# A change to a kernel

A Trainium2 kernel in raw Bass. Each change is traced through the code before it is run; then its result is given, and at the end why.

## The inputs

The reference program's inputs, by name, type and shape:

~~~text
x: float32 [32, 128, 128]
ctx_1024: float32 [32, 77, 128]
g_xattn: float32 [1]
g_ffn: float32 [1]
L0_xattn_w_q: float32 [128, 128]
L0_xattn_w_k: float32 [128, 128]
L0_xattn_w_v: float32 [128, 128]
L0_xattn_w_o: float32 [128, 128]
L0_ffn_sW1: float32 [1, 128, 512]
L0_ffn_sb1: float32 [1, 512]
L0_ffn_sW2: float32 [1, 512, 128]
L0_ffn_sb2: float32 [1, 128]
L0_ffn_rW1: float32 [15, 128, 256]
L0_ffn_rb1: float32 [15, 256]
L0_ffn_rW2: float32 [15, 256, 128]
L0_ffn_rb2: float32 [15, 128]
L0_ffn_gW: float32 [128, 15]
L0_ffn_gb: float32 [15]
~~~

## The kernel

This version passes the check below. Parts that the changes do not touch are left out, as marked.

~~~python
import math
from contextlib import ExitStack
import concourse.bass as bass
from concourse import mybir
P = 128
F32 = mybir.dt.float32
F32R = mybir.dt.float32r
ALU = mybir.AluOpType
ACT = mybir.ActivationFunctionType
AX = mybir.AxisListType
EPS = 1e-5
def flamingo_kernel(nc, x, ctxT, g_xattn, g_ffn, wqT, wkT, wvT, woT, w_chunks, b1_cols, b2_rows,
                    gW, gb, ident, head_of_row, gate_rows, rev_idx, out):
    B, S, D = x.shape
    KP = ctxT.shape[1] // B
    KV = KP - 1
    H, DK = 16, 8
    HQ = P // DK // 4
    GB = 4
    NG = B // GB
    GT = GB * S
    E = gW.shape[1]
    NCH = w_chunks.shape[2]
    CR, CS = 2, 4
    AHEAD = 3
    ROUTE = 25
    assert NCH == CS + E * CR
    SCALE = float(DK) ** -0.5
    BODY = 2 * GB
    LEAD = 3
    HG = H // HQ
    KS = 3 * HQ * DK
    HH = H // 2
    VB = HH * (P + DK) + P // 2
    NF = 4
    PIECES = ((0, None, None), (1, None, 2), (None, None, None), (3, None, None))
    PARTS = (((0, 1), (), (2, 3)), ((), (), (4,)), ((5, 6), (7,), ()), ((), (), ()))
    GR = HQ * DK
    with ExitStack() as ctx:
        def sb(name, shape, dt=F32):
            return ctx.enter_context(nc.sbuf_tensor(name, shape, dt))
        def sem(name):
            return ctx.enter_context(nc.semaphore(name))
# ... lines 44 to 51 left out
        gb_bc = sb("gb_bc", [P, E])
        ident_sb = sb("ident_sb", [P, P])
        head_mask = sb("head_mask", [P, HQ])
        gate_pick = sb("gate_pick", [P, E + 1])
# ... lines 56 to 66 left out
        xnT = sb("xnT", [P, GT])
        q_stack = sb("q_stack", [P, 2, HG, GT], F32R)
        k_stack = sb("k_stack", [P, HG, GB * KP])
        k_heads = sb("k_heads", [P, 2, HG, HQ, GB * KP], F32R)
        max_cols = sb("max_cols", [P, 2, HG, KS + HQ], F32R)
        ident_r = sb("ident_r", [P, P], F32R)
        v_all = sb("v_all", [P, 2, GT])
        v_den = sb("v_den", [P, 2, 2, VB])
# ... lines 75 to 85 left out
        top, total, inverse, place = (sb(n, [P, GB]) for n in ("top", "total", "inverse", "place"))
        gated_g = sb("gated_g", [P, 2, GB, E + 1])
        gatesT = sb("gatesT", [P, 2, GT], F32R)
        lgT = xnT[0:E, :]
        w_hi = k_heads[:].rearrange("p u g h k -> p (u g h k)")[:, 0:2 * NCH * P].rearrange("p (m c f) -> p m c f", m=2, c=NCH)
# ... lines 91 to 99 left out
        psum = ctx.enter_context(nc.psum_tensor("psum", [P, 8, 512], F32))
# ... lines 101 to 106 left out
        passed = sem("passed")
        w_in = sem("w_in")
        x_in = sem("x_in")
        moe_in = sem("moe_in")
        zeroed = sem("zeroed")
        fill_zeroed = sem("fill_zeroed")
        tanh_done = sem("tanh_done")
# ... lines 114 to 120 left out
        v_den_ready = sem("v_den_ready")
        id_ready = sem("id_ready")
        s_done = sem("s_done")
        max_done = sem("max_done")
# ... lines 125 to 148 left out
        b2_split = sem("b2_split")
        gates_fill = sem("gates_fill")
        x2T_done = sem("x2T_done")
        x2_hi_ready = sem("x2_hi_ready")
# ... lines 153 to 169 left out
        def walk(eng, slot):
            for o in range(LEAD):
                slot(0, o)
            with eng.Fori(0, NG // 2 - 1) as i:
                for o in range(LEAD, LEAD + BODY):
                    slot(i, o)
            for o in range(LEAD, LEAD + BODY):
                slot(NG // 2 - 1, o)
        def front_bank(g, j):
            return psum[:, 5 + j % 3, :] if isinstance(g, int) and g == 0 else f_ps
        def prep_bank(i, o, bank):
            return 5 if isinstance(i, int) and i * 2 + o == 0 else bank
        def below(i, o, limit):
            return not isinstance(i, int) or i * BODY + o < limit
        def walk_groups(eng, group):
            group(0, 0)
            with eng.Fori(0, NG // 2 - 1) as i:
                for o in (1, 2):
                    group(i, o)
            group(NG // 2 - 1, 1)
        @block.sync
        def _(sp):
            def load_group(i, u):
                g = i * 2 + u
                sp.wait_ge(x_in, g * 32)
                sp.sem_inc(passed, 1)
                if not isinstance(i, int) or i > 0:
                    sp.wait_ge(front_out, (i * 2 + (u - 1)) * NF)
                    sp.sem_inc(passed, 1)
                sp.dma_start(x_all[:, bass.ds(g * GB, GB), :],
                             x[bass.ds(g * GB, GB), :, :].rearrange("b t d -> t b d")).then_inc(x_in, 16)
                sp.dma_start(ctx_buf[:, u, :], ctxT[:, bass.ds(g * (GB * KP), GB * KP)]).then_inc(x_in, 16)
            load_group(0, 0)
            for dst, src in ((w_kT, wkT), (ident_sb, ident), (w_qT, wqT), (w_vT, wvT), (head_mask, head_of_row), (w_oT, woT)):
                sp.dma_start(dst[:], src).then_inc(w_in, 16)
            load_group(0, 1)
            sp.wait_ge(fill_zeroed, 2)
            for dst, src in ((gates[:, 0:1], g_xattn.rearrange("(a b) -> a b", a=1).partition_broadcast(P)),
                             (gates[:, 1:2], g_ffn.rearrange("(a b) -> a b", a=1).partition_broadcast(P)),
                             (gb_bc[:], gb.rearrange("(a e) -> a e", a=1).partition_broadcast(P)),
                             (rev_sb[:], rev_idx), (gw_sb[:], gW), (gate_pick[:], gate_rows),
                             (b2[0:E + 1, :], b2_rows), (b2[32:32 + E + 1, :], b2_rows), (b1c[:], b1_cols)):
                sp.dma_start(dst, src).then_inc(moe_in, 16)
            with sp.Fori(1, NG // 2) as i:
                for u in range(2):
                    load_group(i, u)
            sp.wait_ge(k_heads_ready, NG)
            sp.wait_ge(v_den_ready, B)
            def load_weights(i, r):
                p = i * 4 + r
                if not isinstance(i, int) or i > 0:
                    sp.wait_ge(w_split, (i * 4 + (r - 3)) * 2)
                    sp.sem_inc(passed, 1)
                sp.dma_start(w_raw[r], w_chunks[:, :, bass.ds(p * 2, 2), :]).then_inc(w_raw_in[r], 16)
            for r in range(4):
                load_weights(0, r)
            with sp.Fori(1, NCH // 8) as i:
                for r in range(4):
                    load_weights(i, r)
            load_weights(NCH // 8, 0)
            def group(i, o):
                j = i * 2 + o
                sp.wait_ge(y_ready, j + 1)
                sp.sem_inc(passed, 1)
                sp.dma_start(out[bass.ds(j * GB, GB), :, :].rearrange("b t d -> t b d"),
                             out_buf[:, o % 2, :].rearrange("p (b d) -> p b d", b=GB)).then_inc(y_out, 16)
                sp.wait_ge(y_out, (j + 1) * 16)
                sp.sem_inc(out_free, 1)
            sp.sem_inc(out_free, 2)
            walk_groups(sp, group)
        @block.gpsimd
        def _(pool):
            pool.memset(half_pow[:], -0.5)
            pool.memset(euler[:], math.e)
            pool.memset(max_cols[:].bitcast(F32), 0.0)
            pool.memset(probs[:], 0.0)
            pool.memset(k_stack[:], -1.0).then_inc(zeroed, 1)
            def rstd(g):
                pool.wait_ge(ln1_var, g + 1)
                nc.gpsimd.tensor_tensor(rstd1[:], var1[:], half_pow[:, 0:GB], ALU.pow).then_inc(ln1_rstd, 1)
            def expand_k(g, u):
                pool.wait_ge(front_out, g * NF + 1)
                pool.sem_inc(passed, 1)
                for hh in range(HQ):
                    ins = nc.gpsimd.tensor_scalar(k_heads[:, u, :, hh, :], k_stack[:], head_mask[:, hh:hh + 1], 1.0, ALU.mult, ALU.mult)
                ins.then_inc(k_heads_ready, 1)
            def place_v(i, o):
                n = i * BODY + o
                u, b = o // GB % 2, o % GB
                pool.wait_ge(front_out, (i * 2 + (o // GB + 1)) * NF)
                pool.sem_inc(passed, 1)
                if o >= 2:
                    pool.wait_ge(av_done, n * 2 - 2)
                    pool.sem_inc(passed, 1)
                for p in range(2):
                    dst = v_den[0:KV, o % 2, p, p * 64:p * 64 + HH * (P + DK)].rearrange("k (h c) -> k h c", h=HH)[:, :, 0:DK]
                    src = v_all[0:KV, u, b * P + p * 64:b * P + p * 64 + 64].rearrange("k (h c) -> k h c", h=HH)
                    ins = nc.gpsimd.tensor_copy(dst, src)
                ins.then_inc(v_den_ready, 1)
            pool.wait_ge(zeroed, 1)
            rstd(0)
            pool.memset(v_den[:], 0.0).then_inc(zeroed, 1)
            pool.wait_ge(zeroed, 2)
            for r in range(2):
                for p in range(2):
                    ones = v_den[:, r, p, (1 - p) * 64:(1 - p) * 64 + HH * (P + DK)].rearrange("k (h c) -> k h c", h=HH)[:, :, 0:DK]
                    ins = pool.memset(ones, 1.0)
            ins.then_inc(zeroed, 1)
            pool.wait_ge(zeroed, 3)
            pool.wait_ge(w_in, 6 * 16)
            expand_k(0, 0)
            rstd(1)
            def slot(i, o):
                if below(i, o, B):
                    place_v(i, o)
                if o % GB == 1 and below(i, o, B - GB):
                    expand_k(i * 2 + o // GB + 1, (o // GB + 1) % 2)
                if o % GB == 3 and below(i, o, B - 2 * GB):
                    rstd(i * 2 + o // GB + 2)
            walk(pool, slot)
            def rstd2_of(k, cols):
                pool.wait_ge(ln2_var, k + 1)
                nc.gpsimd.tensor_tensor(rstd2[:, cols], var2[:, cols], half_pow[:, cols], ALU.pow).then_inc(ln2_rstd, 1)
            rstd2_of(0, slice(0, GB))
            pool.wait_ge(st_done, B * HG)
            for p in range(NCH // 2):
                if p == 4:
                    rstd2_of(1, slice(GB, B - GB))
                    rstd2_of(2, slice(B - GB, B))
                chunks = slice(p * 2, p * 2 + 2)
                pool.wait_ge(w_raw_in[p % 4], (p // 4 + 1) * 16)
                nc.gpsimd.tensor_scalar(w_hi[:, :, chunks, :], w_raw[p % 4], 1.0, 1.0, ALU.mult, ALU.mult).then_inc(w_split, 1)
                pool.wait_ge(w_split, p * 2 + 1)
                nc.gpsimd.tensor_tensor(w_lo[:, :, chunks, :], w_raw[p % 4], w_hi[:, :, chunks, :].bitcast(F32), ALU.subtract).then_inc(w_split, 1)
            def group(i, o):
                j = i * 2 + o
                if not isinstance(j, int) or j < NG - 1:
                    pool.wait_ge(route_step, (j + 1) * ROUTE + 3)
                    pool.sem_inc(passed, 1)
                    nc.gpsimd.tensor_tensor(weights[:], euler[:], logits[:], ALU.pow).then_inc(soft_exp, 1)
            walk_groups(pool, group)
        @block.scalar
        def _(act):
            def leading(i, gi, unit):
                g = i * 2 + gi
                u = gi % 2
                j, hg = unit // HG * 2, unit % HG
                src = front_bank(g, j)[hg * GR:(hg + 1) * GR]
                if hg == 0:
                    act.wait_ge(front_done, g * NF + (j + 1))
                for r in (1, 0) if j == 0 else (2, 0):
                    if j == 0:
                        ins = nc.scalar.activation(k_stack[r * GR:(r + 1) * GR, hg, :].bitcast(F32R), src[:, 0:GB * KP], ACT.Copy)
                    else:
                        ins = nc.scalar.activation(q_stack[r * GR:(r + 1) * GR, u, hg, :], src, ACT.Copy)
                ins.then_inc(front_hi, 1)
            def denominators(i, o):
                n = i * BODY + o
                act.wait_ge(av_done, n * 2 + 2)
                if o >= 1:
                    act.wait_ge(rden_done, n)
                lower, upper = o_ps[o % 2]
                nc.scalar.activation(den[0:64, :], lower[64:128, :], ACT.Copy)
                nc.scalar.activation(den[64:128, :], upper[0:64, :], ACT.Copy).then_inc(den_out, 1)
            act.wait_ge(zeroed, 1)
            for unit in range(2 * HG):
                leading(0, 0, unit)
            act.wait_ge(moe_in, 9 * 16)
            nc.scalar.activation(tanh_g[:], gates[:], ACT.Tanh).then_inc(tanh_done, 1)
            act.wait_ge(fill_zeroed, 2)
            def max_rows(i, o):
                u, b = o // GB % 2, o % GB
                act.wait_ge(mT_done, i * BODY + (o + 1))
                nc.scalar.activation(q_stack[KS:KS + HQ, u, :, b * S:(b + 1) * S],
                                     m_ps[KS:KS + HQ, :].rearrange("r (g s) -> r g s", g=HG), ACT.Copy).then_inc(m_ready, 1)
            def x2_leading(i, o):
                act.wait_ge(x2T_done, i * 2 + (o + 1))
                nc.scalar.activation(x2_hi[:, o % 2, :], psum[:, prep_bank(i, o, 6), :], ACT.Copy).then_inc(x2_hi_ready, 1)
            def exps(i, o, g):
                n = i * BODY + o
                act.wait_ge(st_done, n * 4 + (g + 1))
                if g == 0 and o >= 2:
                    act.wait_ge(av_done, n * 2 - 2)
                nc.scalar.activation(probs[0:KV, o % 2, g * 512:(g + 1) * 512], st_ps[g % 2][0:KV, :],
                                     ACT.Exp, scale=SCALE).then_inc(exp_done, 1)
            def slot(i, o):
                parts = PARTS[o % GB] if below(i, o, B - GB) else ((), (), ())
                if o >= 2 and below(i, o, B + 2):
                    denominators(i, o - 2)
                if below(i, o, B):
                    exps(i, o, 0)
                    exps(i, o, 1)
                for unit in parts[0]:
                    leading(i, o // GB + 1, unit)
                if below(i, o, B):
                    exps(i, o, 2)
                    exps(i, o, 3)
                for unit in parts[1]:
                    leading(i, o // GB + 1, unit)
                if below(i, o + 1, B):
                    max_rows(i, o + 1)
                for unit in parts[2]:
                    leading(i, o // GB + 1, unit)
                if not below(i, o, B + 1):
                    if i * BODY + o == B + 1:
                        x2_leading(0, 0)
            max_rows(0, 0)
            walk(act, slot)
            def logits_turned_out(i, o):
                act.wait_ge(lgT_done, i * 2 + (o + 1))
                nc.scalar.activation(lgT, psum[0:E, prep_bank(i, o, 7), :], ACT.Copy).then_inc(lgT_out, 1)
            def exp_logits(i, o):
                act.wait_ge(route_step, (i * 2 + o) * ROUTE + 3)
                nc.scalar.activation(weights[:], logits[:], ACT.Exp).then_inc(soft_exp, 1)
            def gelu(i, o, c):
                m = (i * 2 + o) * NCH + c
                act.wait_ge(l1_done, m + 1)
                if c < CS:
                    dst = hid_gated[(2 * o + c) % 4]
                    if isinstance(m, int) and m < 4:
                        act.wait_ge(av_done, B * 2)
                    else:
                        act.wait_ge(h_lo_ready, m - 3)
                else:
                    dst = hid[:, c % 2, :]
                    before = (i * 2 + o) * (NCH - CS) + (c - CS - 1)
                    if not isinstance(before, int) or before > 0:
                        act.wait_ge(h_gated, before)
                nc.scalar.activation(dst, psum[:, c % 2, :], ACT.Gelu, bias=b1c[:, c:c + 1]).then_inc(gelu_done, 1)
            def leading_h(i, o, c):
                m = (i * 2 + o) * NCH + c
                if c < CS:
                    act.wait_ge(gelu_done, m + 1)
                else:
                    act.wait_ge(h_gated, (i * 2 + o) * (NCH - CS) + (c - CS + 1))
                if not isinstance(m, int) or m >= 4:
                    act.wait_ge(l2_done, m - 3)
                nc.scalar.activation(h_hi[:, (2 * o + c) % 4, :], hid_gated[(2 * o + c) % 4], ACT.Copy).then_inc(h_hi_ready, 1)
            def gate_leading(i, o):
                act.wait_ge(gT_done, i * 2 + (o + 1))
                nc.scalar.activation(gatesT[0:E + 1, o % 2, :], psum[0:E + 1, prep_bank(i, o, 7), :], ACT.Copy).then_inc(gT_hi, 1)
            def group(i, o):
                last = isinstance(i, int) and i * 2 + o == NG - 1
                for c in range(NCH):
                    if c + 1 < NCH:
                        gelu(i, o, c + 1)
                    elif not last:
                        gelu(i, o + 1, 0)
                    leading_h(i, o, c)
                    if not last:
                        if c == 3:
                            x2_leading(i, o + 1)
                        if c == 7:
                            logits_turned_out(i, o + 1)
                        if c == 31:
                            gate_leading(i, o + 1)
                    if isinstance(i, int) and i * 2 + o == 0 and c == 2:
                        gate_leading(0, 0)
            logits_turned_out(0, 0)
            exp_logits(0, 0)
            gelu(0, 0, 0)
            walk_groups(act, group)
        @block.vector
        def _(dve):
            def front_copy(i, gi, j):
                g = i * 2 + gi
                ps = front_bank(g, j)
                dve.wait_ge(front_done, g * NF + (j + 1))
                if j == 1:
                    nc.vector.tensor_copy(xnT[:], ps).then_inc(front_out, 1)
                else:
                    nc.vector.tensor_copy(v_all[0:KV, gi % 2, :], ps[0:KV, :]).then_inc(front_out, 1)
            def trailing(i, gi, unit):
                g = i * 2 + gi
                u = gi % 2
                j, hg = unit // HG * 2, unit % HG
                src = front_bank(g, j)[hg * GR:(hg + 1) * GR]
                dve.wait_ge(front_hi, g * (2 * HG) + (unit + 1))
                if j == 0:
                    ins = nc.vector.tensor_tensor(k_stack[2 * GR:3 * GR, hg, :].bitcast(F32R), src[:, 0:GB * KP],
                                                  k_stack[0:GR, hg, :], ALU.subtract)
                else:
                    ins = nc.vector.tensor_tensor(q_stack[GR:2 * GR, u, hg, :], src,
                                                  q_stack[0:GR, u, hg, :].bitcast(F32), ALU.subtract)
                if hg == HG - 1:
                    ins.then_inc(front_out, 1)
            def ln1_stats(i, gi):
                g = i * 2 + gi
                dve.wait_ge(x_in, (g + 1) * 32)
                dve.sem_inc(passed, 1)
                for b in range(GB):
                    ins = nc.vector.bn_stats(stats[:, b, :], x_all[:, bass.ds(g * GB + b, 1), :].rearrange("p a d -> p (a d)"))
                ins.then_inc(stats1_done, 1)
                dve.wait_ge(stats1_done, g + 1)
                dve.sem_inc(passed, 1)
                for b in range(GB):
                    ins = nc.vector.bn_aggr(mv1[:, b, :], stats[:, b, :])
                ins.then_inc(mv1_done, 1)
                dve.wait_ge(mv1_done, g + 1)
                nc.vector.tensor_scalar(var1[:], mv1[:, :, 1:2].rearrange("p b a -> p (b a)"), EPS, None, ALU.add).then_inc(ln1_var, 1)
            def ln1_apply(i, gi):
                g = i * 2 + gi
                dve.wait_ge(ln1_rstd, g + 1)
                for b in range(GB):
                    ins = nc.vector.tensor_scalar(xn[:, b, :], x_all[:, bass.ds(g * GB + b, 1), :].rearrange("p a d -> p (a d)"),
                                                  mv1[:, b, 0:1], rstd1[:, b:b + 1], ALU.subtract, ALU.mult)
                ins.then_inc(xn_ready, 1)
            nc.vector.memset(q_stack[KS:P, :, :, :].bitcast(F32), 0.0).then_inc(fill_zeroed, 1)
            ln1_stats(0, 0)
            dve.wait_ge(w_in, 6 * 16)
            nc.vector.tensor_copy(ident_r[:], ident_sb[:]).then_inc(id_ready, 1)
            ln1_apply(0, 0)
            nc.vector.memset(b2[:], 0.0).then_inc(fill_zeroed, 1)
            nc.vector.memset(gatesT[:].bitcast(F32), 0.0).then_inc(gates_fill, 1)
            nc.vector.memset(gated_g[:], 1.0).then_inc(gates_fill, 1)
            dve.wait_ge(zeroed, 2)
            for unit in range(HG):
                trailing(0, 0, unit)
            front_copy(0, 0, 1)
            for unit in range(HG, 2 * HG):
                trailing(0, 0, unit)
            front_copy(0, 0, 3)
            ln1_stats(0, 1)
            def maxima(i, o, g):
                n = i * BODY + o
                if o >= 2 and g == 0:
                    dve.wait_ge(mT_done, n - 1)
                dve.wait_ge(s_done, n * 4 + (g + 1))
                nc.vector.tensor_reduce(max_cols[:, o % 2, g, KS:KS + HQ],
                                        s_ps[g % 2][:, 0:HQ * KP].rearrange("q (h k) -> q h k", h=HQ), AX.X, ALU.max).then_inc(max_done, 1)
            def tile(n):
                return x_all[:, bass.ds(n, 1), :].rearrange("p a d -> p (a d)")
            def residual(i, o):
                n = i * BODY + o
                dve.wait_ge(wo_done, n + 1)
                nc.vector.scalar_tensor_tensor(tile(n), y_ps, tanh_g[:, 0:1], tile(n), ALU.mult, ALU.add).then_inc(x1_done, 1)
            def residual_stats(i, o):
                n = i * BODY + o
                dve.wait_ge(x1_done, n + 1)
                dve.sem_inc(passed, 1)
                nc.vector.bn_stats(stats2[:, bass.ds(n, 1), :].rearrange("p a d -> p (a d)"), tile(n)).then_inc(stats2_done, 1)
            def invert(i, o):
                dve.wait_ge(den_out, i * BODY + (o + 1))
                nc.vector.reciprocal(r_den[:], den[:]).then_inc(rden_done, 1)
            def normalise(i, o):
                n = i * BODY + o
                lower, upper = o_ps[o % 2]
                dve.wait_ge(rden_done, n + 1)
                if o >= 2:
                    dve.wait_ge(wo_done, n - 1)
                nc.vector.tensor_tensor(onT[0:64, o % 2, :], lower[0:64, :], r_den[0:64, :], ALU.mult)
                nc.vector.tensor_tensor(onT[64:128, o % 2, :], upper[64:128, :], r_den[64:128, :], ALU.mult).then_inc(on_ready, 1)
            for g in range(HG):
                maxima(0, 0, g)
            dve.wait_ge(tanh_done, 1)
            def split_small():
                dve.wait_ge(moe_in, 9 * 16)
                nc.vector.tensor_copy(gate_pick_r[:], gate_pick[:])
                nc.vector.tensor_copy(gw_parts[:, 0, :], gw_sb[:]).then_inc(b2_split, 1)
                nc.vector.tensor_copy(b2_parts[:, 0, :], b2[:]).then_inc(b2_split, 1)
                dve.wait_ge(b2_split, 2)
                nc.vector.tensor_tensor(gw_parts[:, 1, :], gw_sb[:], gw_parts[:, 0, :].bitcast(F32), ALU.subtract).then_inc(b2_split, 1)
                nc.vector.tensor_tensor(b2_parts[:, 1, :], b2[:], b2_parts[:, 0, :].bitcast(F32), ALU.subtract).then_inc(b2_split, 1)
            def ln2_stats(k, first, end):
                dve.wait_ge(stats2_done, end)
                for n in range(first, end):
                    ins = nc.vector.bn_aggr(mv2[:, n, :], stats2[:, n, :])
                ins.then_inc(mv2_done, 1)
                dve.wait_ge(mv2_done, k + 1)
                nc.vector.tensor_scalar(var2[:, first:end], mv2[:, first:end, 1:2].rearrange("p b a -> p (b a)"), EPS, None,
                                        ALU.add).then_inc(ln2_var, 1)
            def normalise_group(i, o):
                j = i * 2 + o
                if isinstance(j, int) and j < 2:
                    dve.wait_ge(ln2_rstd, 2 * j + 1)
                if not isinstance(j, int) or j > 0:
                    dve.wait_ge(x2T_done, j)
                    dve.sem_inc(passed, 1)
                for b in range(GB):
                    t = j * GB + b
                    ins = nc.vector.tensor_scalar(xn[:, b, :], x_all[:, bass.ds(t, 1), :].rearrange("p a d -> p (a d)"),
                                                  mv2[:, bass.ds(t, 1), 0:1].rearrange("p a d -> p (a d)"),
                                                  rstd2[:, bass.ds(t, 1)], ALU.subtract, ALU.mult)
                ins.then_inc(xn2_ready, 1)
            def x2_trailing(i, o):
                dve.wait_ge(x2_hi_ready, i * 2 + (o + 1))
                nc.vector.tensor_tensor(x2_lo[:, o % 2, :], psum[:, prep_bank(i, o, 6), :], x2_hi[:, o % 2, :].bitcast(F32), ALU.subtract).then_inc(x2_lo_ready, 1)
            def route(i, o, k):
                j = i * 2 + o
                if k > 0:
                    dve.wait_ge(route_step, j * ROUTE + k)
                    dve.sem_inc(passed, 1)
                r, part = divmod(k - 5, 6)
                def over_e(t):
                    return t[:].unsqueeze(2).broadcast_to([P, GB, E])
                if k == 0:
# ... lines 566 to 581 left out
                elif k == ROUTE - 1:
                    if not isinstance(j, int) or j >= 2:
                        dve.wait_ge(gT_done, j - 1)
                        dve.sem_inc(passed, 1)
                    ins = nc.vector.tensor_tensor(gated_g[:, o % 2, :, 0:E], pick[:], over_e(inverse), ALU.mult)
                elif part == 0:
                    ins = nc.vector.tensor_reduce(top[:], (left if r else weights)[:], AX.X, ALU.max)
# ... lines 589 to 599 left out
            def slot(i, o):
                coming = below(i, o, B - GB)
                parts = PARTS[o % GB] if coming else ((), (), ())
                ended = o >= 2 and below(i, o, B + 2)
                if below(i, o + 1, B):
                    maxima(i, o + 1, 0)
                    maxima(i, o + 1, 1)
                if o >= 3:
                    residual(i, o - 3)
                if ended:
                    invert(i, o - 2)
                if o >= 3:
                    residual_stats(i, o - 3)
                if ended:
                    normalise(i, o - 2)
                if below(i, o + 1, B):
                    maxima(i, o + 1, 2)
                    maxima(i, o + 1, 3)
                for unit in parts[0]:
                    trailing(i, o // GB + 1, unit)
                if coming and o % GB == 0:
                    ln1_apply(i, o // GB + 1)
                if coming and o % GB == 1:
                    front_copy(i, o // GB + 1, 1)
                for unit in parts[1] + parts[2]:
                    trailing(i, o // GB + 1, unit)
                if coming and o % GB == 3:
                    front_copy(i, o // GB + 1, 3)
                if o % GB == 3 and below(i, o, B - 2 * GB):
                    ln1_stats(i, o // GB + 2)
                if not below(i, o, B - 2):
                    first = i * BODY + o - (B - 2)
                    if first == 0:
                        split_small()
                        ln2_stats(0, 0, GB)
                    elif first == 1:
                        ln2_stats(1, GB, B - GB)
                        normalise_group(0, 0)
                    elif first == 3:
                        x2_trailing(0, 0)
                    elif first == 4:
                        ln2_stats(2, B - GB, B)
            walk(dve, slot)
            def gate_trailing(i, o):
                dve.wait_ge(gT_hi, i * 2 + (o + 1))
                nc.vector.tensor_tensor(gatesT[32:32 + E + 1, o % 2, :], psum[0:E + 1, prep_bank(i, o, 7), :],
                                        gatesT[0:E + 1, o % 2, :].bitcast(F32), ALU.subtract).then_inc(gT_lo, 1)
            def gate_hidden(i, o, c):
                j = i * 2 + o
                e = (c - CS) // CR
                dve.wait_ge(gelu_done, j * NCH + (c + 1))
                if (c - CS) % CR == 0:
                    dve.wait_ge(spread_done, j * E + (e + 1))
                dve.wait_ge(h_lo_ready, j * NCH + (c - 3))
                nc.vector.tensor_tensor(hid_gated[(2 * o + c) % 4], hid[:, c % 2, :], psum[:, 2 + e % 2, :], ALU.mult).then_inc(h_gated, 1)
            def trailing_h(i, o, c):
                m = (i * 2 + o) * NCH + c
                q = (2 * o + c) % 4
                dve.wait_ge(h_hi_ready, m + 1)
                if not isinstance(m, int) or m >= 4:
                    dve.wait_ge(l2_done, m - 3)
                nc.vector.tensor_tensor(h_lo[:, q, :], hid_gated[q], h_hi[:, q, :].bitcast(F32), ALU.subtract).then_inc(h_lo_ready, 1)
            def yT_leaves(i, o):
                j = i * 2 + o
                dve.wait_ge(l2_done, (j + 1) * NCH)
                if not isinstance(j, int) or j > 0:
                    dve.wait_ge(y_turned, j)
                nc.vector.tensor_copy(yT_sb, psum[:, 4 + o % 2, :]).then_inc(yT_out, 1)
            def result(i, o):
                j = i * 2 + o
                dve.wait_ge(y_turned, j + 1)
                dve.sem_inc(passed, 1)
                dve.wait_ge(out_free, j + 1)
                dve.sem_inc(passed, 1)
                nc.vector.scalar_tensor_tensor(out_buf[:, o % 2, :], psum[:, 6, :], tanh_g[:, 1:2],
                                               x_all[:, bass.ds(j * GB, GB), :].rearrange("p a d -> p (a d)"),
                                               ALU.mult, ALU.add).then_inc(y_ready, 1)
            def group(i, o):
# ... lines 678 to 708 left out
                if last:
                    yT_leaves(i, o)
                    result(i, o)
            dve.wait_ge(gates_fill, 2)
            for k in range(10):
                route(0, 0, k)
            walk_groups(dve, group)
        @block.tensor
        def _(pe):
            def front(i, gi, j):
                g = i * 2 + gi
                u = gi % 2
                ps = front_bank(g, j)
                if not isinstance(g, int) or g > 0:
                    pe.wait_ge(front_out, g * NF + j)
                elif j >= 3:
                    pe.wait_ge(front_out, j - 2)
                if j == 1:
                    pe.wait_ge(xn_ready, g + 1)
                    for b in range(GB):
                        ins = nc.tensor.transpose(ps[:, b * S:(b + 1) * S], xn[:, b, :], ident_sb[:])
                elif j == 0:
                    pe.wait_ge(x_in, (g + 1) * 32)
                    ins = nc.tensor.matmul(ps[:, 0:GB * KP], w_kT[:], ctx_buf[:, u, :], start=True, stop=True)
                elif j == 2:
                    pe.wait_ge(front_out, g * NF + 2)
                    ins = nc.tensor.matmul(ps, w_qT[:], xnT[:], start=True, stop=True)
                else:
                    for b in range(GB):
                        ins = nc.tensor.matmul(ps[0:KV, b * P:(b + 1) * P], ctx_buf[:, u, b * KP:b * KP + KV], w_vT[:],
                                               start=True, stop=True)
                ins.then_inc(front_done, 1)
            def scores(i, o, g):
                n = i * BODY + o
                u, b = o // GB % 2, o % GB
                if b == 0 and g == 0:
                    pe.wait_ge(k_heads_ready, i * 2 + (o // GB + 1))
                    pe.wait_ge(front_out, (i * 2 + o // GB) * NF + 3)
                if o >= 1 or g >= 2:
                    pe.wait_ge(max_done, n * 4 + (g - 1))
                rhs = k_heads[0:KS, u, g, :, b * KP:(b + 1) * KP]
                nc.tensor.matmul(s_ps[g % 2][:, 0:HQ * KP].rearrange("q (h k) -> q h k", h=HQ),
                                 q_stack[0:KS, u, g, b * S:(b + 1) * S], rhs, start=True, stop=True).then_inc(s_done, 1)
            def turn_max(i, o):
                n = i * BODY + o
                pe.wait_ge(max_done, n * 4 + 4)
                if o >= 4:
                    pe.wait_ge(x1_done, n - 3)
                for g in range(HG):
                    ins = nc.tensor.matmul(m_ps[0:KS + HQ, g * S:(g + 1) * S], max_cols[:, o % 2, g, :], ident_r[:],
                                           start=True, stop=True)
                ins.then_inc(mT_done, 1)
            def scores_t(i, o, g):
                n = i * BODY + o
                u, b = o // GB % 2, o % GB
                if g == 0:
                    pe.wait_ge(m_ready, n + 1)
                if o >= 1 or g >= 2:
                    pe.wait_ge(exp_done, n * 4 + (g - 1))
                for hh in range(HQ):
                    ins = nc.tensor.matmul(st_ps[g % 2][0:KV, hh * S:(hh + 1) * S], k_heads[:, u, g, hh, b * KP:b * KP + KV],
                                           q_stack[:, u, g, b * S:(b + 1) * S], start=True, stop=True)
                ins.then_inc(st_done, 1)
            def values(i, o, p, heads):
                n = i * BODY + o
                if p == 0 and heads[0] == 0:
                    pe.wait_ge(exp_done, n * 4 + 4)
                    pe.wait_ge(v_den_ready, n + 1)
                    if o >= 2:
                        pe.wait_ge(on_ready, n - 1)
                for h in heads:
                    ins = nc.tensor.matmul(o_ps[o % 2][p], v_den[:, o % 2, p, h * P:(h + 1) * P],
                                           probs[:, o % 2, (p * HH + h) * S:(p * HH + h + 1) * S],
                                           start=(h == 0), stop=(h == HH - 1))
                if heads[-1] == HH - 1:
                    ins.then_inc(av_done, 1)
            def project(i, o):
                n = i * BODY + o
                pe.wait_ge(on_ready, n + 1)
                if below(i, o + 3, B):
                    pe.wait_ge(m_ready, n + 4)
                else:
                    pe.wait_ge(x1_done, n)
                nc.tensor.matmul(y_ps, onT[:, o % 2, :], w_oT[:], start=True, stop=True).then_inc(wo_done, 1)
            pe.wait_ge(w_in, 6 * 16)
            pe.wait_ge(id_ready, 1)
            for j in range(NF):
                front(0, 0, j)
            for g in range(HG):
                scores(0, 0, g)
            def turn_x2(i, o):
                j = i * 2 + o
                pe.wait_ge(xn2_ready, j + 1)
                if not isinstance(j, int) or j >= 3:
                    pe.wait_ge(y_ready, j - 2)
                for b in range(GB):
                    ins = nc.tensor.transpose(psum[:, prep_bank(i, o, 6), b * S:(b + 1) * S], xn[:, b, :], ident_sb[:])
                ins.then_inc(x2T_done, 1)
            def slot(i, o):
                pieces = PIECES[o % GB] if below(i, o, B - GB) else (None, None, None)
                now, ahead, behind = below(i, o, B), below(i, o + 1, B), o >= 1 and below(i, o, B + 1)
                early, late = range(HH // 2), range(HH // 2, HH)
                if now:
                    scores_t(i, o, 0)
                    scores_t(i, o, 1)
                if ahead:
                    scores(i, o + 1, 0)
                    scores(i, o + 1, 1)
                if o >= 3:
                    project(i, o - 3)
                if behind:
                    values(i, o - 1, 0, early)
                if ahead:
                    scores(i, o + 1, 2)
                    scores(i, o + 1, 3)
                if pieces[0] is not None:
                    front(i, o // GB + 1, pieces[0])
                if behind:
                    values(i, o - 1, 0, late)
                if now:
                    scores_t(i, o, 2)
                    scores_t(i, o, 3)
                if pieces[1] is not None:
                    front(i, o // GB + 1, pieces[1])
                if behind:
                    values(i, o - 1, 1, early)
                if ahead:
                    turn_max(i, o + 1)
                if pieces[2] is not None:
                    front(i, o // GB + 1, pieces[2])
                if behind:
                    values(i, o - 1, 1, late)
                if not below(i, o, B) and i * BODY + o == B:
                    turn_x2(0, 0)
            turn_max(0, 0)
            walk(pe, slot)
            def logits_turned(i, o):
                j = i * 2 + o
                pe.wait_ge(x2_lo_ready, j + 1)
                if not isinstance(j, int) or j > 0:
                    pe.wait_ge(gT_lo, j)
                ps = psum[0:E, prep_bank(i, o, 7), :]
                nc.tensor.matmul(ps, gw_parts[:, 0, :], x2_hi[:, o % 2, :], start=True, stop=False)
                nc.tensor.matmul(ps, gw_parts[:, 0, :], x2_lo[:, o % 2, :], start=False, stop=False)
                nc.tensor.matmul(ps, gw_parts[:, 1, :], x2_hi[:, o % 2, :], start=False, stop=True).then_inc(lgT_done, 1)
            def turn_logits(i, o):
                pe.wait_ge(lgT_out, i * 2 + (o + 1))
                pe.sem_inc(passed, 1)
                for b in range(GB):
                    ins = nc.tensor.transpose(psum[:, prep_bank(i, o, 7), b * E:(b + 1) * E], lgT[:, b * S:(b + 1) * S], ident_sb[0:E, 0:E])
                ins.then_inc(lg_done, 1)
            def turn_gates(i, o):
                pe.wait_ge(route_step, (i * 2 + (o + 1)) * ROUTE)
                for b in range(GB):
                    ins = nc.tensor.transpose(psum[0:E + 1, prep_bank(i, o, 7), b * S:(b + 1) * S], gated_g[:, o % 2, b, :], ident_sb[:])
                ins.then_inc(gT_done, 1)
            def spread_gates(i, o, e):
                j = i * 2 + o
                if e == 0:
                    pe.wait_ge(gT_lo, j + 1)
                before = j * (NCH - CS) + (e - 1) * CR
                if not isinstance(before, int) or before > 0:
                    pe.wait_ge(h_gated, before)
                nc.tensor.matmul(psum[:, 2 + e % 2, :], gate_pick_r[:, e:e + 1].broadcast_to([P, P]), gatesT[:, o % 2, :],
                                 start=True, stop=True).then_inc(spread_done, 1)
            def layer1(i, o, c):
                j = i * 2 + o
                m = j * NCH + c
                if not isinstance(m, int) or m >= 2:
                    pe.wait_ge(gelu_done, m - 1)
                if isinstance(j, int) and j == 0 and c % 2 == 0:
                    pe.wait_ge(w_split, c + 2)
                ps = psum[:, c % 2, :]
                nc.tensor.matmul(ps, w_hi[:, 0, c, :], x2_hi[:, o % 2, :], start=True, stop=False)
                nc.tensor.matmul(ps, w_hi[:, 0, c, :], x2_lo[:, o % 2, :], start=False, stop=False)
                nc.tensor.matmul(ps, w_lo[:, 0, c, :], x2_hi[:, o % 2, :], start=False, stop=True).then_inc(l1_done, 1)
            def layer2(i, o, c):
                m = (i * 2 + o) * NCH + c
                q = (2 * o + c) % 4
                pe.wait_ge(h_hi_ready, m + 1)
                pe.wait_ge(h_lo_ready, m + 1)
                ps = psum[:, 4 + o % 2, :]
                nc.tensor.matmul(ps, w_hi[:, 1, c, :], h_hi[:, q, :], start=False, stop=False, skip_group_check=True)
                nc.tensor.matmul(ps, w_hi[:, 1, c, :], h_lo[:, q, :], start=False, stop=False, skip_group_check=True)
                nc.tensor.matmul(ps, w_lo[:, 1, c, :], h_hi[:, q, :], start=False, stop=c == NCH - 1, skip_group_check=True).then_inc(l2_done, 1)
            def start_yT(i, o):
                j = i * 2 + o
                if not isinstance(j, int) or j >= 2:
                    pe.wait_ge(yT_out, j - 1)
                for k, part in enumerate((x2_hi, x2_lo)):
                    nc.tensor.matmul(psum[:, 4 + o % 2, :], ident_r[:], part[:, o % 2, :], start=k == 0, stop=False, skip_group_check=True)
            def output_biases(i, o):
                pe.wait_ge(gT_lo, i * 2 + (o + 1))
                for part in range(2):
                    nc.tensor.matmul(psum[:, 4 + o % 2, :], b2_parts[:, part, :], gatesT[:, o % 2, :], start=False, stop=False, skip_group_check=True)
            def turn_yT(i, o):
                j = i * 2 + o
                pe.wait_ge(yT_out, j + 1)
                if not isinstance(j, int) or j < NG - 2:
                    pe.wait_ge(x2_lo_ready, j + 3)
                elif j == NG - 1:
                    pe.wait_ge(y_ready, j)
                for b in range(GB):
                    ins = nc.tensor.transpose(psum[:, 6, b * S:(b + 1) * S], yT_sb[:, b * S:(b + 1) * S], ident_sb[:])
                ins.then_inc(y_turned, 1)
            def group(i, o):
                first = isinstance(i, int) and i * 2 + o == 0
                last = isinstance(i, int) and i * 2 + o == NG - 1
                for c in range(NCH):
                    ahead = c + AHEAD
                    if ahead < NCH:
# ... lines 920 to 951 left out
_INS = ["x", "ctxT", "g_xattn", "g_ffn", "wqT", "wkT", "wvT", "woT", "w_chunks", "b1_cols", "b2",
        "gW", "gb", "ident", "head_of_row", "gate_rows", "rev_idx"]
def kernel(**inputs):
# ... lines 955 to 979 left out
    for name in _INS:
        a = np.ascontiguousarray(data[name])
        arrays[f"in_{name}"] = a
        args.append(nc.dram_tensor(f"in_{name}", a.shape, mybir.dt.from_np(a.dtype), kind="ExternalInput").ap())
    shape = data["x"].shape
    args.append(nc.dram_tensor("out_0", shape, F32, kind="ExternalOutput").ap())
# ... lines 986 to 989 left out
~~~

## The check

Each version is built for the chip and then run in the instruction-level simulator with its race detector on. The run must end, and the outputs must be finite and agree with the reference within bounds. A version can fail by a data race, a semaphore race, a deadlock, NaN or inf, wrong values, a read of memory that it has not written, or a refusal by the build. The simulator fills memory that was never written with NaN and refuses most reads of bytes that still belong to an earlier tile.

## Change 1, to the kernel above

~~~diff
--- before.py
+++ after.py
@@ -268,6 +268,8 @@
                 ins.then_inc(v_den_ready, 1)
             pool.wait_ge(zeroed, 1)
             rstd(0)
+            pool.wait_ge(w_in, 6 * 16)
+            expand_k(0, 0)
             pool.memset(v_den[:], 0.0).then_inc(zeroed, 1)
             pool.wait_ge(zeroed, 2)
             for r in range(2):
@@ -276,8 +278,6 @@
                     ins = pool.memset(ones, 1.0)
             ins.then_inc(zeroed, 1)
             pool.wait_ge(zeroed, 3)
-            pool.wait_ge(w_in, 6 * 16)
-            expand_k(0, 0)
             rstd(1)
             def slot(i, o):
                 if below(i, o, B):
@@ -331,6 +331,8 @@
                 lower, upper = o_ps[o % 2]
                 nc.scalar.activation(den[0:64, :], lower[64:128, :], ACT.Copy)
                 nc.scalar.activation(den[64:128, :], upper[0:64, :], ACT.Copy).then_inc(den_out, 1)
+            act.wait_ge(w_in, 6 * 16)
+            nc.scalar.activation(ident_r[:], ident_sb[:], ACT.Copy).then_inc(id_ready, 1)
             act.wait_ge(zeroed, 1)
             for unit in range(2 * HG):
                 leading(0, 0, unit)
@@ -476,16 +478,16 @@
                 ins.then_inc(xn_ready, 1)
             nc.vector.memset(q_stack[KS:P, :, :, :].bitcast(F32), 0.0).then_inc(fill_zeroed, 1)
             ln1_stats(0, 0)
-            dve.wait_ge(w_in, 6 * 16)
-            nc.vector.tensor_copy(ident_r[:], ident_sb[:]).then_inc(id_ready, 1)
             ln1_apply(0, 0)
             nc.vector.memset(b2[:], 0.0).then_inc(fill_zeroed, 1)
+            dve.wait_ge(zeroed, 1)
+            for unit in range(HG // 2):
+                trailing(0, 0, unit)
+            front_copy(0, 0, 1)
+            for unit in range(HG // 2, HG):
+                trailing(0, 0, unit)
             nc.vector.memset(gatesT[:].bitcast(F32), 0.0).then_inc(gates_fill, 1)
             nc.vector.memset(gated_g[:], 1.0).then_inc(gates_fill, 1)
-            dve.wait_ge(zeroed, 2)
-            for unit in range(HG):
-                trailing(0, 0, unit)
-            front_copy(0, 0, 1)
             for unit in range(HG, 2 * HG):
                 trailing(0, 0, unit)
             front_copy(0, 0, 3)
@@ -791,7 +793,6 @@
                     pe.wait_ge(x1_done, n)
                 nc.tensor.matmul(y_ps, onT[:, o % 2, :], w_oT[:], start=True, stop=True).then_inc(wo_done, 1)
             pe.wait_ge(w_in, 6 * 16)
-            pe.wait_ge(id_ready, 1)
             for j in range(NF):
                 front(0, 0, j)
             for g in range(HG):
@@ -840,6 +841,7 @@
                     values(i, o - 1, 1, late)
                 if not below(i, o, B) and i * BODY + o == B:
                     turn_x2(0, 0)
+            pe.wait_ge(id_ready, 1)
             turn_max(0, 0)
             walk(pe, slot)
             def logits_turned(i, o):
~~~

### Trace

1. The hunks in order.
 - Pool: `wait_ge(w_in, 96)` and `expand_k(0, 0)` move ahead of the `v_den` memsets (`k_stack`, `k_heads`, `front_out`, `zeroed`).
 - Pool: the old copy of those lines is removed.
 - ACT: gains a wait on `w_in` and a Copy of `ident_sb` into `ident_r`, which increments `id_ready`.
 - DVE: loses its `w_in` wait and the `ident_r` copy. It waits for `zeroed` 1 instead of 2, and the order becomes trailing 0-1, `front_copy(0, 0, 1)`, trailing 2-3, two memsets, trailing 4-7.
 - PE: the `id_ready` wait moves to just before `turn_max(0, 0)`.

2. Constants: HQ = 128 // 8 // 4 = 4, HG = 4, GR = 32, KS = 96, NF = 4. Units 0-3 are the K parts (j = 0); units 4-7 are the Q parts (j = 2).

3. Could the early `expand_k` deadlock? Pool raises `zeroed` to 1 with its own memset. `rstd(0)` needs `ln1_var` 1, which DVE gives in `ln1_stats(0, 0)` before any new wait. `expand_k(0, 0)` needs `front_out` 1. DVE reaches that after `zeroed` 1, `front_hi` 1 and 2 (ACT needs `w_in` and `zeroed` 1), and `front_done` 2 (PE needs `x_in`, `w_in`, `xn_ready`). None of these needs `zeroed` 2. `rstd(1)` later needs `ln1_var` 2, from `ln1_stats(0, 1)`, and the DVE lines before it do not wait for Pool's `v_den` memsets. No cycle.

4. Is `ident_r` safe on ACT? It is an SBUF-to-SBUF Copy with an F32R output, a form ACT already writes for `q_stack`. `w_in` 96 covers the `ident_sb` load. The first reader is `turn_max`, whose `ident_r[:]` operand follows PE's wait for `id_ready` 1; `start_yT` is later on PE. The transposes in `front` read `ident_sb`, covered by PE's own `w_in` wait. This closes.

5. Does lowering `zeroed` from 2 to 1 expose a buffer to DVE? `trailing` writes `k_stack`, and `zeroed` 1 is attached to the `k_stack` memset. `maxima` writes `max_cols`, but only after `s_done`, which follows `k_heads_ready` from a later Pool instruction. `v_den` is not touched by the DVE attention lines behind this wait (its later use as `hid_gated` comes after `av_done` B * 2), and PE reads it only after `v_den_ready`. Closed. The two moved memsets keep their `gates_fill` increments, and DVE still waits for 2.

6. What does each `front_out` value mean now? Before, trailing unit 3 (`if hg == HG - 1: ins.then_inc(front_out, 1)`) gave 1 and the `xnT` copy gave 2. Now `for unit in range(HG // 2)` runs units 0 and 1, where hg is 0 and 1, with no increment. `front_copy(0, 0, 1)` gives 1. Units 2 and 3 follow, and unit 3 gives 2. Units 4-7 still give 3, and the `v_all` copy gives 4.

7. Is PE hurt by the swap? `front(0, 0, 2)` waits for `g * NF + 2` = 2, so both increments have landed and `xnT` is ready. `front(0, 0, 3)` waits for only 1 and writes bank 5 + 3 % 3 = 5, the bank units 0-3 read. It sits behind the wait for 2 on the same queue, so unit 3 has completed. `scores(0, 0, 0)` waits for 3. PE is safe.

8. Is Pool hurt? `expand_k(0, 0)` does `pool.wait_ge(front_out, g * NF + 1)`, that is 1, then reads `k_stack[:]`, all 128 partitions and all four hg. At value 1 only units 0 and 1 are done. Unit 2 writes `k_stack[64:96, 2, :]` and unit 3 writes `k_stack[64:96, 3, :]` after the increment on DVE. ACT's leading writes to rows 0-63 at hg 2 and 3 reach Pool only through `front_hi` 3 and 4, which DVE waits for in those same units.

9. Does another wait order them? Pool's earlier waits are `zeroed` 1, `ln1_var` 1 and `w_in` 96, all unrelated to units 2 and 3. The next Pool wait comes after the reads. As the Trainium skill's architecture page puts it, engines run independently and synchronize only through semaphores. The accesses are unordered, and the reads may take -1.0 from the memset.

10. Do later groups share this? `PARTS[0]` finishes units 0-3 in the slot with o % GB == 0, and `front_copy(..., 1)` comes at o % GB == 1. There 1 still means K is done. Group 0 alone is affected.

11. Is it a semaphore race? All increments of `front_out` come from DVE in a fixed order; the wait is simply one too low for its data. The unordered read against DVE's writes exists on every schedule, with wrong scores only a possible consequence. The deadlock and operand questions closed. The forecast is a data race on `k_stack` between Pool's first `expand_k` and DVE's trailing units 2 and 3, with ACT's leading writes there also unordered.

Verdict before the run: it fails with a data race (chance of passing: 3 in 100).

### Result

The version failed with a data race.

~~~text
RaceCondition: Single-core race (core 0)
READ(k_stack) without proper synchronization with prior op WRITE(k_stack) which is Activation instruction #6, but this READ is only synchronized with Activation instructions through #5.
Prior Instruction I-595 : ACT Activation out=[dt.float32r@k_stack_set+40560:[[1248, 32], [1, 312]]] in=[dt.float32@psum_set+264704:[[4096, 32], [1, 312]], 0, 1, 0] func=ActivationFunctionType.Copy 
Current Instruction I-276 :  PL TensorScalarPtr out=[dt.float32r@k_heads_set:[[9984, 128], [1248, 4], [1, 312]]] in=[dt.float32@k_stack_set:[[1248, 128], [1, 1248]], dt.float32@head_mask_set:[[4, 128], [1, 1]], 1] op0=AluOpType.mult reverse0=False op1=AluOpType.mult reverse1=False apply_transpose=False is_tensor_scalar_addr=False is_scalar_tensor_tensor=False is_tensor_tensor_scan=False negate_second_output=False 
~~~

## Trying a fix

Step 8 found it. Offset 40560 = 32 * 1248 + 2 * 312: ACT I-595 writes `k_stack` rows 32-63 at hg 2, unit 2's first copy. Pool's I-276 reads all of `k_stack` at `front_out` 1; only value 2, from unit 3, covers it.

~~~diff
--- before.py
+++ after.py
@@ -270,4 +270,5 @@
             rstd(0)
             pool.wait_ge(w_in, 6 * 16)
+            pool.wait_ge(front_out, 2)
             expand_k(0, 0)
             pool.memset(v_den[:], 0.0).then_inc(zeroed, 1)
~~~

At `front_out` 2, DVE has finished trailing units 0-3, whose `front_hi` waits also cover ACT's K copies, so Pool's read is ordered. Later groups keep their threshold. A deadlock is the new risk: units 2 and 3 need only `front_hi` 3 and 4, which need no later Pool work. All `front_out` increments come from DVE in order. A fault hidden among the moved lines remains possible, but none is visible in the printed ones. Chance of passing: 93 in 100.

The patched version passed the check.

The pass confirms that raising Pool's first threshold to 2 orders all four K parts ahead of `expand_k(0, 0)`; the patched version was not run on a chip. It cures the fault and keeps every line of the change. Pool gives up only an unsafe overlap with units 2 and 3, yet still waits for the `xnT` copy, which it does not read. The wait for 1 inside `expand_k` is now redundant for group 0.

## Why change 1 failed

The rule that decides the case comes from the code: a wait on a shared counter whose increments come in a fixed order stands for whichever increment reaches that value. Before the change, unit 3 raised `front_out` to 1 ahead of `front_copy(0, 0, 1)`, so Pool's wait for 1 covered all K parts.

A chip could be harmed too: the Trainium skill's architecture page has engines synchronize only through semaphores, so Pool can read the -1.0 left by the memset. The failing version was not run on a chip.

The trace in hindsight. Steps 6 and 8 decided it and hold; step 8 also named the ACT writes at hg 2 and 3, and the message reports one of these rather than a DVE write. Step 4 is wrong in one clause: ACT's `q_stack` copies read PSUM (`src = front_bank(g, j)`), so they share the Copy function and the F32R output with the new copy, but not its SBUF source; its conclusion stands. The patched version keeps the early `expand_k`, the ACT copy of `ident_r`, the lowered `zeroed` wait and the swapped increments, so the doubts of steps 3, 4, 5 and 7 are settled for the simulator. No deciding step rested on left-out lines.

To carry over. When work is reordered on an engine whose several instructions raise one counting semaphore, recount which increment gives each value and check every waiter for the data it reads or overwrites, including accesses by a third engine that only that increment orders.
